# Final block: output projection, third layer norm and router logits unrolled into four 512-token passes across the PSUM banks

A Trainium2 kernel in raw Bass, reviewed for correctness before it was run.

## The reference

~~~python
import numpy as np
import jax
import jax.numpy as jnp
def _softmax(x, axis=-1):
    return jax.nn.softmax(x, axis=axis)
def _gelu(x):
    return jax.nn.gelu(x, approximate=True)
def _silu(x):
    return jax.nn.silu(x)
def _sigmoid(x):
    return jax.nn.sigmoid(x)
def _layernorm(x, axis=-1, eps=1e-05):
    m = jnp.mean(x, axis=axis, keepdims=True)
    v = jnp.var(x, axis=axis, keepdims=True)
    return (x - m) / jnp.sqrt(v + eps)
def _scatter_add(tgt, idx, src, axis=0):
    return tgt.at[idx].add(src)
def _segment_sum(src, seg, n):
    return jax.ops.segment_sum(src, seg, n)
kernel_name = 'mk_decoder_preln_d1_seqx_r8_a33182'
def setup_inputs(seed: int=0):
    np.random.seed(seed)
    _w = jnp.asarray
    def _rec_inputs():
        import jax
        import jax.numpy as jnp
        _rk = jax.random.key(seed)
        x = -0.0002928 + 1 * jax.random.normal(jax.random.fold_in(_rk, 1), (8, 256, 128), jnp.float32)
        _lenS = 256 - jax.random.randint(jax.random.fold_in(_rk, 7), (8,), 0, max(1, 256 // 4) + 1, jnp.int32)
        _lenS2 = 1601 - jax.random.randint(jax.random.fold_in(_rk, 8), (8,), 0, max(1, 1601 // 4) + 1, jnp.int32)
        _ctx_1024P = jax.random.normal(jax.random.fold_in(_rk, 11), (8, 16, 128), jnp.float32)
        _ctx_1024c = jax.random.dirichlet(jax.random.fold_in(_rk, 511), 0.3 * jnp.ones((16,), jnp.float32), (8, 1601))
        _ctx_1024t = jnp.einsum('bsk,bkd->bsd', _ctx_1024c, _ctx_1024P)
        _ctx_1024t = _ctx_1024t * jax.lax.rsqrt(jnp.mean(jnp.square(_ctx_1024t)) + 1e-12) * 0.953939
        ctx_1024 = -1.39393e-06 + 0.999914 * (_ctx_1024t + 0.3 * jax.random.normal(jax.random.fold_in(_rk, 611), (8, 1601, 128), jnp.float32))
        return (x, ctx_1024)
    x, ctx_1024 = _rec_inputs()
    def _L0_attn_setup():
        import jax, jax.numpy as jnp
        import numpy as np
        from jax import lax
        D_MODEL = 128
        D_STATE = 64
        HEADDIM = 64
        EXPAND = 2
        D_INNER = EXPAND * D_MODEL
        NHEADS = D_INNER // HEADDIM
        ROPE_FRACTION = min(0.5, HEADDIM / D_STATE)
        ROPE_DIM = int(ROPE_FRACTION * D_STATE)
        key = jax.random.key(seed)
        ks = jax.random.split(key, 8)
        B, L = (2, 256)
        d_in_proj = 2 * D_INNER + 2 * D_STATE + NHEADS
        x = jax.random.normal(ks[0], (B, L, D_MODEL), dtype=jnp.float32)
        W_in = jax.random.normal(ks[1], (D_MODEL, d_in_proj), dtype=jnp.float32) * 0.02
        W_out = jax.random.normal(ks[2], (D_INNER, D_MODEL), dtype=jnp.float32) * 0.02
        dt_bias = jax.random.normal(ks[3], (NHEADS,), dtype=jnp.float32) * 0.1
        A_log = jnp.log(jax.random.uniform(ks[4], (NHEADS,), minval=1.0, maxval=16.0, dtype=jnp.float32))
        D_skip = jnp.ones((NHEADS,), dtype=jnp.float32)
        norm_weight = jnp.ones((D_INNER,), dtype=jnp.float32)
        return {'x': x, 'W_in': W_in, 'W_out': W_out, 'dt_bias': dt_bias, 'A_log': A_log, 'D_skip': D_skip, 'norm_weight': norm_weight}
    _L0_attn_all = _L0_attn_setup()
    _L0_attn_in = {k: v for k, v in _L0_attn_all.items() if k in ('W_in', 'W_out', 'dt_bias', 'A_log', 'D_skip', 'norm_weight')}
    del _L0_attn_all
    def _L0_xattn_setup():
        import jax, jax.numpy as jnp
        import numpy as np
        D_MODEL = 128
        HEADS = 16
        DK = D_MODEL // HEADS
        B, S = (1, 512)
        key = jax.random.key(seed)
        ks = jax.random.split(key, 11)
        sd = 1.0 / np.sqrt(D_MODEL)
        return {'q': jax.random.normal(ks[0], (B, S, D_MODEL), jnp.float32), 'k': jax.random.normal(ks[1], (B, S, D_MODEL), jnp.float32), 'v': jax.random.normal(ks[2], (B, S, D_MODEL), jnp.float32), 'Wq': jax.random.uniform(ks[3], (D_MODEL, D_MODEL), jnp.float32, -sd, sd), 'bq': jax.random.uniform(ks[4], (D_MODEL,), jnp.float32, -sd, sd), 'Wk': jax.random.uniform(ks[5], (D_MODEL, DK), jnp.float32, -sd, sd), 'bk': jax.random.uniform(ks[6], (DK,), jnp.float32, -sd, sd), 'Wv': jax.random.uniform(ks[7], (D_MODEL, DK), jnp.float32, -sd, sd), 'bv': jax.random.uniform(ks[8], (DK,), jnp.float32, -sd, sd), 'Wo': jax.random.uniform(ks[9], (D_MODEL, D_MODEL), jnp.float32, -sd, sd), 'bo': jax.random.uniform(ks[10], (D_MODEL,), jnp.float32, -sd, sd)}
    _L0_xattn_all = _L0_xattn_setup()
    _L0_xattn_in = {k: v for k, v in _L0_xattn_all.items() if k in ('Wq', 'bq', 'Wk', 'bk', 'Wv', 'bv', 'Wo', 'bo')}
    del _L0_xattn_all
    def _L0_ffn_setup():
        import jax, jax.numpy as jnp
        import numpy as np
        TOP_K = 2
        NUM_EXPERTS = 8
        key = jax.random.key(seed)
        ks = jax.random.split(key, 8)
        h, d, ds, E = (128, 64, 128, NUM_EXPERTS)
        s = 1.0 / np.sqrt(h)
        return {'x': jax.random.normal(ks[0], (2, 256, h), jnp.float32), 'router': jax.random.normal(ks[1], (h, E), jnp.float32) * s, 'experts_gate': jax.random.normal(ks[2], (E, h, d), jnp.float32) * s, 'experts_up': jax.random.normal(ks[3], (E, h, d), jnp.float32) * s, 'experts_down': jax.random.normal(ks[4], (E, d, h), jnp.float32) * (1.0 / np.sqrt(d)), 'shared_gate': jax.random.normal(ks[5], (h, ds), jnp.float32) * s, 'shared_up': jax.random.normal(ks[6], (h, ds), jnp.float32) * s, 'shared_down': jax.random.normal(ks[7], (ds, h), jnp.float32) * (1.0 / np.sqrt(ds))}
    _L0_ffn_all = _L0_ffn_setup()
    _L0_ffn_in = {k: v for k, v in _L0_ffn_all.items() if k in ('router', 'experts_gate', 'experts_up', 'experts_down', 'shared_gate', 'shared_up', 'shared_down')}
    del _L0_ffn_all
    return {'x': x, 'ctx_1024': ctx_1024, 'L0_attn_W_in': _L0_attn_in['W_in'], 'L0_attn_W_out': _L0_attn_in['W_out'], 'L0_attn_dt_bias': _L0_attn_in['dt_bias'], 'L0_attn_A_log': _L0_attn_in['A_log'], 'L0_attn_D_skip': _L0_attn_in['D_skip'], 'L0_attn_norm_weight': _L0_attn_in['norm_weight'], 'L0_xattn_Wq': _L0_xattn_in['Wq'], 'L0_xattn_bq': _L0_xattn_in['bq'], 'L0_xattn_Wk': _L0_xattn_in['Wk'], 'L0_xattn_bk': _L0_xattn_in['bk'], 'L0_xattn_Wv': _L0_xattn_in['Wv'], 'L0_xattn_bv': _L0_xattn_in['bv'], 'L0_xattn_Wo': _L0_xattn_in['Wo'], 'L0_xattn_bo': _L0_xattn_in['bo'], 'L0_ffn_router': _L0_ffn_in['router'], 'L0_ffn_experts_gate': _L0_ffn_in['experts_gate'], 'L0_ffn_experts_up': _L0_ffn_in['experts_up'], 'L0_ffn_experts_down': _L0_ffn_in['experts_down'], 'L0_ffn_shared_gate': _L0_ffn_in['shared_gate'], 'L0_ffn_shared_up': _L0_ffn_in['shared_up'], 'L0_ffn_shared_down': _L0_ffn_in['shared_down']}
def reference(x, ctx_1024, L0_attn_W_in, L0_attn_W_out, L0_attn_dt_bias, L0_attn_A_log, L0_attn_D_skip, L0_attn_norm_weight, L0_xattn_Wq, L0_xattn_bq, L0_xattn_Wk, L0_xattn_bk, L0_xattn_Wv, L0_xattn_bv, L0_xattn_Wo, L0_xattn_bo, L0_ffn_router, L0_ffn_experts_gate, L0_ffn_experts_up, L0_ffn_experts_down, L0_ffn_shared_gate, L0_ffn_shared_up, L0_ffn_shared_down):
    import jax
    import jax.numpy as jnp
    def _L0_attn_ref(x, W_in, W_out, dt_bias, A_log, D_skip, norm_weight):
        import jax, jax.numpy as jnp
        import numpy as np
        from jax import lax
        D_MODEL = 128
        D_STATE = 64
        HEADDIM = 64
        EXPAND = 2
        D_INNER = EXPAND * D_MODEL
        NHEADS = D_INNER // HEADDIM
        ROPE_FRACTION = min(0.5, HEADDIM / D_STATE)
        ROPE_DIM = int(ROPE_FRACTION * D_STATE)
        Bsz, L, _ = x.shape
        H, P, N = (NHEADS, HEADDIM, D_STATE)
        pairs = ROPE_DIM // 2
        zxbcdt = x @ W_in
        z = zxbcdt[..., :D_INNER]
        xs = zxbcdt[..., D_INNER:2 * D_INNER].reshape(Bsz, L, H, P)
        Bm = zxbcdt[..., 2 * D_INNER:2 * D_INNER + N]
        Cm = zxbcdt[..., 2 * D_INNER + N:2 * D_INNER + 2 * N]
        dt = jax.nn.softplus(zxbcdt[..., 2 * D_INNER + 2 * N:] + dt_bias)
        decay = jnp.exp(-jnp.exp(A_log) * dt)
        inv_freq = 1.0 / 10000.0 ** (jnp.arange(pairs, dtype=jnp.float32) / pairs)
        angle = dt[..., None] * inv_freq
        cos, sin = (jnp.cos(angle), jnp.sin(angle))
        def step(h, inp):
            dt_t, dec_t, B_t, C_t, x_t, cos_t, sin_t = inp
            hr = h[:, :, :ROPE_DIM, :].reshape(Bsz, H, pairs, 2, P)
            h1, h2 = (hr[..., 0, :], hr[..., 1, :])
            c, s = (cos_t[..., None], sin_t[..., None])
            rot = jnp.stack([c * h1 - s * h2, s * h1 + c * h2], axis=-2)
            h_rot = jnp.concatenate([rot.reshape(Bsz, H, ROPE_DIM, P), h[:, :, ROPE_DIM:, :]], axis=2)
            h_new = dec_t[..., None, None] * h_rot + dt_t[..., None, None] * B_t[:, None, :, None] * x_t[:, :, None, :]
            y_t = jnp.einsum('bhnp,bn->bhp', h_new, C_t)
            return (h_new, y_t)
        h0 = jnp.zeros((Bsz, H, N, P), x.dtype)
        lfirst = lambda a: jnp.moveaxis(a, 1, 0)
        inputs = (lfirst(dt), lfirst(decay), lfirst(Bm), lfirst(Cm), lfirst(xs), lfirst(cos), lfirst(sin))
        _, ys = lax.scan(step, h0, inputs)
        y = jnp.moveaxis(ys, 0, 1) + D_skip[None, None, :, None] * xs
        y = y.reshape(Bsz, L, D_INNER)
        y = y * jax.nn.silu(z)
        y = y * lax.rsqrt(jnp.mean(y * y, axis=-1, keepdims=True) + 1e-05) * norm_weight
        return y @ W_out
    def _L0_xattn_ref(q, k, v, Wq, bq, Wk, bk, Wv, bv, Wo, bo):
        import jax, jax.numpy as jnp
        import numpy as np
        D_MODEL = 128
        HEADS = 16
        DK = D_MODEL // HEADS
        B, S = (1, 512)
        b, s, d = q.shape
        qp = (q @ Wq + bq).reshape(b, s, HEADS, DK).transpose(0, 2, 1, 3)
        kp = k @ Wk + bk
        vp = v @ Wv + bv
        scores = jnp.einsum('bhqd,bkd->bhqk', qp, kp)
        attn = jax.nn.softmax(scores, axis=-1)
        out = jnp.einsum('bhqk,bkd->bhqd', attn, vp)
        out = out.transpose(0, 2, 1, 3).reshape(b, s, d)
        return out @ Wo + bo
    def _L0_ffn_ref(x, router, experts_gate, experts_up, experts_down, shared_gate, shared_up, shared_down):
        import jax, jax.numpy as jnp
        import numpy as np
        TOP_K = 2
        NUM_EXPERTS = 8
        b, s, h = x.shape
        E = router.shape[1]
        shared_act = jax.nn.silu(jnp.einsum('bsh,hd->bsd', x, shared_gate))
        shared_up_out = jnp.einsum('bsh,hd->bsd', x, shared_up)
        shared_out = jnp.einsum('bsd,dh->bsh', shared_act * shared_up_out, shared_down)
        router_probs = jax.nn.softmax(jnp.einsum('bsh,he->bse', x, router), axis=-1)
        topk_probs, topk_idx = jax.lax.top_k(router_probs, TOP_K)
        coef = jnp.sum(jax.nn.one_hot(topk_idx, E, dtype=x.dtype) * topk_probs[..., None], axis=2)
        coef = coef.reshape(b * s, E)
        x_flat = x.reshape(b * s, h)
        gate = jnp.einsum('th,ehd->etd', x_flat, experts_gate)
        up = jnp.einsum('th,ehd->etd', x_flat, experts_up)
        expert_out = jnp.einsum('etd,edh->eth', jax.nn.silu(gate) * up, experts_down)
        routed = jnp.einsum('eth,te->th', expert_out, coef)
        return routed.reshape(b, s, h) + shared_out
    x = x + _L0_attn_ref(_layernorm(x, axis=-1), L0_attn_W_in, L0_attn_W_out, L0_attn_dt_bias, L0_attn_A_log, L0_attn_D_skip, L0_attn_norm_weight)
    x = x + _L0_xattn_ref(_layernorm(x, axis=-1), ctx_1024, ctx_1024, L0_xattn_Wq, L0_xattn_bq, L0_xattn_Wk, L0_xattn_bk, L0_xattn_Wv, L0_xattn_bv, L0_xattn_Wo, L0_xattn_bo)
    x = x + _L0_ffn_ref(_layernorm(x, axis=-1), L0_ffn_router, L0_ffn_experts_gate, L0_ffn_experts_up, L0_ffn_experts_down, L0_ffn_shared_gate, L0_ffn_shared_up, L0_ffn_shared_down)
    return x
_drawn_inputs = setup_inputs
def setup_inputs(seed=0):
    import zlib
    import numpy as np
    out = dict(_drawn_inputs(seed))
    spreads = {'L0_attn_D_skip': (1.0, 0.2), 'L0_attn_norm_weight': (1.0, 0.2)}
    factors = {'L0_attn_dt_bias': 3.342, 'L0_attn_A_log': 7.841, 'L0_xattn_bq': 4.307, 'L0_xattn_bk': 8.0}
    for name, (base, spread) in spreads.items():
        noise = np.random.default_rng([zlib.crc32(name.encode()), seed]).standard_normal(out[name].shape)
        drawn = base * np.exp(spread * noise) if base else spread * noise
        out[name] = jnp.asarray(drawn.astype(out[name].dtype))
    for name, factor in factors.items():
        out[name] = (out[name] * factor).astype(out[name].dtype)
    return out
~~~

## The kernel before

This version passed the check below.

Parts that the change does not touch are left out, as marked.

~~~python
from contextlib import ExitStack
import numpy as np
import concourse.bass as bass
from concourse import mybir
B, L, D = 8, 256, 128
P = 128
CH = L // P
NT = B * CH
NH, HD, NS = 4, 64, 64
DI = NH * HD
PAIRS = 16
XH, DK = 16, 8
S = 1601
KT = -(-S // P)
SP = KT * P
TAIL = S - (KT - 1) * P
NE, ED, SD = 8, 64, 128
HT = (NE * ED + SD) // P
EPS = 1e-5
PARTS = 3
QK = PARTS * PARTS * DK
MROW = 96
GH = XH // 2
GC = GH * L
NB = GC // 512
NQ = GC // P
SPANS = 4
SPAN = -(-S // SPANS)
LOGCAP = 200.0
ROUND = 1.5 * 2.0 ** 23
TWO_PI_HI = float(np.float32(6.28125))
TWO_PI_LO = float(np.float32(2 * np.pi - 6.28125))
PI = float(np.nextafter(np.float32(np.pi), np.float32(0)))
SCRATCH = 18200
CST_IDENT, CST_GT, CST_LE, CST_FREQ, CST_RANK, CST_SEL, CST_W = 0, 128, 256, 384, 400, 408, 408 + 4 * 128
def shape_constants():
# ... lines 37 to 42 left out
    c[:, CST_FREQ:CST_FREQ + PAIRS] = freq.astype(np.float32)
    c[:, CST_RANK:CST_RANK + NE] = NE - np.arange(NE)
    for k in range(HT - 1):
        for row in range(PARTS * NE):
            e = row % NE
            if e // 2 == k:
                at = CST_SEL + k * P + (e % 2) * ED
                c[row, at:at + ED] = 1.0
    return c
class Steps:
    def __init__(self, eng, sem, index=0, per=0, settle=None):
        self.eng, self.sem, self.base, self.per, self.k, self.settle = eng, sem, index * per, per, 0, settle
    def __call__(self, ins):
        self.k += 1
        ins.then_inc(self.sem, 1)
        self.eng.wait_ge(self.sem, self.base + self.k)
        if self.settle:
            self.settle(self.eng)
    def end(self):
        assert self.k == self.per, (self.sem, self.k, self.per)
PRIME = 2
PRIMED = (("projected", 2), ("z_saved", 2), ("bcd_saved", 2), ("xnT_saved", 0), ("xn_turned", 0), ("ctxT_saved", 4),
          ("kv_made", 0), ("kv_turned", 0), ("k_stacked", 0), ("ks_turned", 2), ("ks_saved", 2),
          ("b_rotated", 0), ("b_plain", 0), ("c_ready", 0), ("dtx_made", 0), ("seg_made", 2), ("btt_made", 0),
          ("btt_saved", 0), ("ctt_made", 0), ("ctt_saved", 0), ("seg_summed", 2), ("decays_made", 2),
          ("products_made", 2), ("mixed", 2), ("state_made", 0), ("state_saved", 0), ("y_made", 0), ("y_read", 0),
          ("y_gated", 0), ("yt_made", 0), ("yt_saved", 0), ("mix_out", 0), ("raw_saved", 0), ("squared", 0),
          ("q_stacked", 4), ("keys_max", 0), ("keys_exp", 0), ("values_ready", 0), ("unit_made", SPANS), ("unit_taken", SPANS), ("max_split", 0), ("max_turned", 0),
          ("max_saved", 0), ("max_stacked", 0), ("scored", 2), ("powered", 2), ("summed", 2), ("sums_saved", 0),
          ("sums_turned", 0), ("heads_out", 0),
          ("on_copied", 0), ("on_turned", 0), ("onT_saved", 0), ("o_made", 0), ("x2_made", 0), ("xn3_made", 0),
          ("x3_turned", 0), ("x3_saved", 0), ("lg_made", 0), ("lg_saved", 0), ("gate_made", 2), ("gate_used", 2),
          ("up_made", 2), ("up_used", 2), ("down_made", 0), ("out_made", 0))
TOP_SHIFT = 2
EB = 2
FINAL = 2
POOL_STEPS, MIX_STEPS, SQUARE_STEPS, MAX_STEPS = 8, 5, 1, 4
N_SMALL = 21
LN_STEPS, MID_E, MID_U, MID_DT, MID_CUM, K_STEPS = 5, 2, 3, 11, 15, 4
def layer_norm_sums(step, X, XC, SQ, st):
    ALU, AX = mybir.AluOpType, mybir.AxisListType
    v = step.eng
    step(v.reduce_sum(st[:, 0, :], X, axis=AX.X))
    step(v.tensor_scalar(st[:, 0, :], st[:, 0, :], -1.0 / D, None, ALU.mult))
    step(v.tensor_tensor(XC, X, bc(st[:, 0, :], 2, D), ALU.add))
    step(v.tensor_tensor(SQ, XC, XC, ALU.mult))
    step(v.reduce_sum(st[:, 1, :], SQ, axis=AX.X))
def bc(ap, axis, n):
    v = ap.unsqueeze(axis)
    shape = list(v.shape)
    shape[axis] = n
    return v.to_broadcast(shape)
def build(nc, x, ctx_1024, W_in, W_out, dt_bias, A_log, D_skip, norm_weight, Wq, bq, Wk, bk, Wv, bv, Wo, bo,
          router, e_gate, e_up, e_down, s_gate, s_up, s_down, consts, out):
    f32, bf16 = mybir.dt.float32, mybir.dt.bfloat16
    ALU, ACT, AX = mybir.AluOpType, mybir.ActivationFunctionType, mybir.AxisListType
    ds = bass.ds
    es = ExitStack()
    with es:
        def sb(name, shape, dt=f32):
            return es.enter_context(nc.sbuf_tensor(name, shape, dt))
        def sem(name):
            return es.enter_context(nc.semaphore(name))
        X = sb("X", [P, NT, D])
        Z = sb("Z", [P, NT, DI])
        XS = sb("XS", [P, NT, DI])
        BCD = sb("BCD", [P, NT, 2 * NS + NH])
        COS = sb("COS", [P, NT, NH, PAIRS])
        SIN = sb("SIN", [P, NT, NH, PAIRS])
        KSall = sb("KSall", [P, B, SP], bf16)
        Vall = sb("Vall", [P, B, KT, 32])
        ONall = sb("ONall", [P, NT, D])
        CST = sb("CST", [P, CST_W])
        identb = sb("identb", [P, P], bf16)
        selb = sb("selb", [PARTS * NE, HT - 1, P], bf16)
        bigb = sb("bigb", [P, NH, P], bf16)
        Win = sb("Win", [P, 2 * DI + 2 * NS + NH])
# ... lines 120 to 126 left out
        bkvS = sb("bkvS", [P, 1])
        WoS = sb("WoS", [P, D])
        boS = sb("boS", [P, D])
        RT = sb("RT", [P, NE])
        WG = sb("WG", [P, HT * P])
        WU = sb("WU", [P, HT * P])
        WD = sb("WD", [P, HT, D])
        ident = CST[:, CST_IDENT:CST_IDENT + P]
        mask_gt = CST[:, CST_GT:CST_GT + P]
        mask_le = CST[:, CST_LE:CST_LE + P]
        freq = CST[:, CST_FREQ:CST_FREQ + PAIRS]
        rank = CST[:, CST_RANK:CST_RANK + NE]
        st = sb("st", [P, 4, NT])
        DT = sb("DT", [P, 2, NT, NH])
        CUM = sb("CUM", [P, 2, NT, NH])
        EC = sb("EC", [P, NT, NH])
        tm = sb("tm", [P, 6, NT * NH])
        rs = sb("rs", [P, 3, NT])
        SCR = sb("SCR", [P, SCRATCH])
        taken = [0]
        def scr(shape, dt=f32):
# ... lines 148 to 151 left out
            if dt == bf16:
                v = v.bitcast(bf16)
            if len(shape) == 2:
                v = v.rearrange("p (a b) -> p a b", b=shape[1])
            if len(shape) == 3:
                v = v.rearrange("p (a b c) -> p a b c", b=shape[1], c=shape[2])
            return v
        XC = scr([NT, D])
        SQ = scr([NT, D])
        CTX = [scr([KT, D]) for _ in range(2)]
        CTXT = scr([2048])
        xns = scr([CH, D])
        xnT = scr([CH, P])
        KVT = scr([512])
        KF = scr([16, DK])
        KR = scr([16, DK])
        KPt = [scr([16, DK], bf16) for _ in range(PARTS)]
        KST = scr([16, P], bf16)
        first_top = taken[0]
        ANG = CTX[0][:, 0:8, :].rearrange("p a b -> p (a b)").rearrange("p (n h i) -> p n h i", n=NT, h=NH)
        TR = CTX[1][:, 0:8, :].rearrange("p a b -> p (a b)").rearrange("p (n h i) -> p n h i", n=NT, h=NH)
        T2 = CTXT[:, 0:1024].rearrange("p (n h i) -> p n h i", n=NT, h=NH)
        taken[0] = 2 * NT * D
        BT = [scr([CH, NH, NS]) for _ in range(2)]
        CT = [scr([CH, NH, NS]) for _ in range(2)]
        CE = [scr([NH, NS]) for _ in range(2)]
        BTT = [scr([CH * 2, P]) for _ in range(2)]
        CTZ = [scr([CH, NH, P]) for _ in range(2)]
        LM = [scr([CH, NH, P]) for _ in range(2)]
        dtx = [scr([CH, NH, HD]) for _ in range(2)]
        dtxe = [scr([NH, HD]) for _ in range(2)]
        SR = [scr([NH, P]) for _ in range(CH)]
# ... lines 184 to 187 left out
        CET = scr([2, P])
        HZ = scr([NH, HD])
        Y = scr([CH, DI])
        YT = scr([CH * 2, P])
# ... lines 192 to 195 left out
        QF = scr([512])
        QP = scr([PARTS, B * L], bf16)
# ... lines 198 to 201 left out
        PE_ = scr([EB, NB, 512])
        KSb = [scr([SP], bf16) for _ in range(2)]
        Vc = [scr([KT, 32]) for _ in range(2)]
        NMX = scr([SPANS, NQ])
        NM = scr([NQ])
        NR = scr([NQ])
        MP = scr([PARTS, NQ], bf16)
        MT = scr([P], bf16)
        OT = scr([512])
# ... lines 211 to 213 left out
        SG = Z[:, 8:12, :].rearrange("p a b -> p (a b)").rearrange("p (a b) -> p a b", b=512)
# ... lines 215 to 217 left out
        CP = T8[:, 768:768 + 256].bitcast(bf16).rearrange("p (n e) -> p n e", e=32)
        red = T8[:, 1024:1024 + 16]
        rcp = T8[:, 1040:1040 + 16]
        CR = T8[:, 1056:1056 + 128].rearrange("p (n e) -> p n e", e=NE)
        CTs = Z[:, 12:16, :].rearrange("p a b -> p (a b)")[0:PARTS * NE, :].bitcast(bf16)
        PS = es.enter_context(nc.psum_tensor("PS", [P, 8, 512], f32))
        UNIT, RING, ACC, AUX = 0, 4, 6, 7
        sems = {}
        def S_(name):
            if name not in sems:
                sems[name] = es.enter_context(nc.semaphore(name))
# ... lines 229 to 232 left out
        with nc.Block() as block:
# ... lines 234 to 246 left out
            def _(dve):
                for p in primed[3::4]:
                    dve.sem_inc(p, PRIME)
        def settle(eng):
            eng.sem_inc(S_("settled"), 1)
        q_dram = nc.dram_tensor("q_parts", (XH, PARTS, DK, B * L), bf16, kind="Internal").ap()
# ... lines 253 to 260 left out
        with nc.Block() as block:
# ... lines 262 to 278 left out
            def _(sp):
# ... lines 280 to 283 left out
                def load_context(b, half):
                    main = ctx_1024[:, 0:(KT - 1) * P, :].rearrange("b (p j) d -> p b j d", p=P)
                    tail = ctx_1024[:, (KT - 1) * P:S, :].rearrange("b p d -> p b d")
                    sp.dma_start(CTX[half][:, 0:KT - 1, :].unsqueeze(1), main[:, ds(b, 1)]).then_inc(ctx_in[half], 16)
                    sp.dma_start(CTX[half][0:TAIL, KT - 1:KT, :], tail[:, ds(b, 1)]).then_inc(ctx_in[half], 16)
                load_context(0, 0)
                small = [(WkvS[:, 0:DK], Wk), (WkvS[:, DK:2 * DK], Wv)]
# ... lines 291 to 305 left out
                for k, (gate, up) in enumerate(((e_gate, e_up),)):
                    for to, what in ((WG, gate), (WU, up)):
                        sp.dma_start(to[:, 0:NE * ED].rearrange("p (e d) -> p e d", e=NE),
                                     what.rearrange("e h d -> h e d")).then_inc(w_set, 16)
                sp.dma_start(WG[:, NE * ED:], s_gate).then_inc(w_set, 16)
                sp.dma_start(WU[:, NE * ED:], s_up).then_inc(w_set, 16)
                sp.dma_start(WD[:, 0:HT - 1, :], e_down.rearrange("(k e) d h -> (e d) k h", e=2)).then_inc(w_set, 16)
                sp.dma_start(WD[:, HT - 1, :], s_down).then_inc(w_set, 16)
# ... lines 314 to 338 left out
            def _(act):
# ... lines 340 to 344 left out
                with act.Fori(0, B // 2) as i:
                    for half in range(2):
# ... lines 347 to 351 left out
                        for c in range(CH):
# ... lines 353 to 355 left out
                            nc.scalar.copy(Z[:, n, :], bank(1 + 2 * c)[:, 0:DI].unsqueeze(1))
                            nc.scalar.copy(XS[:, n, :], bank(1 + 2 * c)[:, DI:2 * DI].unsqueeze(1)).then_inc(z_saved[c], 1)
                        if half == 0:
                            act.wait_ge(w_set, 16 * N_SMALL)
# ... lines 360 to 363 left out
                        settle(act)
                        nc.scalar.copy(KSall[:, ds(b, 1), 0:8 * P], bankb(7).unsqueeze(1)).then_inc(ks_saved[0], 1)
                m = Steps(act, mid_act)
                act.wait_ge(mid_vec, MID_E)
# ... lines 368 to 378 left out
            def _(dve):
                dve.wait_ge(c_in, 16)
                nc.vector.tensor_copy(identb[:, :], ident)
                nc.vector.tensor_copy(selb[:, :, :], CST[0:PARTS * NE, CST_SEL:CST_SEL + (HT - 1) * P]
                                      .rearrange("p (k r) -> p k r", k=HT - 1))
                nc.vector.tensor_scalar(bigb[:, :, :], bc(mask_gt, 1, NH), 30000.0, None, ALU.mult).then_inc(consts_cast, 1)
                dve.wait_ge(x_in, 16)
                v = Steps(dve, ln_vec)
# ... lines 387 to 389 left out
                with dve.Fori(0, B // 2) as i:
                    for half in range(2):
                        b = 2 * i + half
                        dve.wait_ge(xn_turned, PRIME + b)
                        n = ds(2 * b, CH)
                        nc.vector.tensor_tensor(xns[:, :, :], XC[:, n, :], bc(st[:, 3, n], 2, D), ALU.mult).then_inc(xn_made, 1)
                        def keep_ctxT(q, n):
                            dve.wait_ge(ctx_turned[q], b + 1)
# ... lines 398 to 456 left out
                CV = CUM[:, :, :, :].rearrange("p k (b c) h -> p k b c h", c=2)
# ... lines 458 to 478 left out
            def _(pe):
# ... lines 480 to 483 left out
                with pe.Fori(0, B // 2) as i:
                    for half in range(2):
# ... lines 486 to 494 left out
                        def project(c):
# ... lines 496 to 499 left out
                            nc.tensor.matmul(bank(2 + 2 * c)[:, 0:2 * NS + NH], xnT[:, c, :], Win[:, 2 * DI:],
                                             start=True, stop=True).then_inc(projected[c], 1)
                        pe.wait_ge(xn_made, b + 1)
                        pe.wait_ge(xnT_saved, PRIME + b)
# ... lines 504 to 540 left out
        with nc.Block() as block:
# ... lines 542 to 553 left out
            B_TURN, C_TURN, SEG, PRODUCTS, STATE, OUTPUT = 0, 1, 2, 4, 6, 7
# ... lines 555 to 573 left out
            def _(pool):
# ... lines 575 to 579 left out
                def mixer(b, h):
# ... lines 581 to 585 left out
                    settle(pool)
                    nc.gpsimd.tensor_copy(BT[h][:, :, :, PAIRS * 2:], bc(Bp, 2, NH)).then_inc(b_plain, 1)
                    pool.wait_ge(ctt_made, PRIME + b - 1)
                    settle(pool)
# ... lines 590 to 604 left out
            def _(act):
                def save_btt(b, h):
                    act.wait_ge(btt_made, PRIME + b + 1)
                    act.wait_ge(products_made[1], PRIME + b - 1)
                    nc.scalar.copy(BTT[h], bank(B_TURN).rearrange("p (a t) -> p a t", t=P)).then_inc(btt_saved, 1)
                def save_ctt(b, h):
                    act.wait_ge(ctt_made, PRIME + b + 1)
# ... lines 612 to 614 left out
                    nc.scalar.copy(z[0:64, :, :, 0, :], v[0:64])
                    nc.scalar.copy(z[64:P, :, :, 1, :], v[64:P]).then_inc(ctt_saved, 1)
                def make_decays(b, h, c):
                    act.wait_ge(seg_summed[c], PRIME + b + 1)
# ... lines 619 to 638 left out
                def save_yt(b):
                    act.wait_ge(yt_made, PRIME + b + 1)
                    act.wait_ge(mix_out, PRIME + b)
                    nc.scalar.copy(YT, bank(B_TURN).rearrange("p (a t) -> p a t", t=P)).then_inc(yt_saved, 1)
                def ahead(b, h):
                    save_btt(b, h)
# ... lines 645 to 663 left out
            def _(dve):
# ... lines 665 to 673 left out
                def make_seg(b, c):
                    dve.wait_ge(seg_summed[c], PRIME + b)
                    settle(dve)
                    adt = DT[:, 1, ds(2 * b + c, 1), :].rearrange("p n h -> p (n h)")
                    nc.vector.tensor_tensor(SR[c], bc(mask_le, 1, NH), bc(adt, 2, P), ALU.mult).then_inc(seg_made[c], 1)
                def mix(b, h, c):
                    dve.wait_ge(decays_made[c], PRIME + b + 1)
# ... lines 681 to 683 left out
                def gate_y(b):
# ... lines 685 to 692 left out
                    dve.wait_ge(y_made, PRIME + b + 1)
                    nc.vector.tensor_tensor(Y, Y, bank(OUTPUT).rearrange("p (c e) -> p c e", c=CH), ALU.add).then_inc(y_read, 1)
                    dve.wait_ge(y_read, PRIME + b + 1)
                    nc.vector.tensor_tensor(Y, Y, Z[:, n, :], ALU.mult).then_inc(y_gated, 1)
                def keep_raw(b):
# ... lines 698 to 701 left out
                    nc.vector.tensor_copy(rs[:, 0, n], rms)
                    nc.vector.tensor_copy(XC[:, n, :], bank(C_TURN)[:, 0:L].rearrange("p (c d) -> p c d", c=CH)).then_inc(raw_saved, 1)
                def body(b, h, last=False):
                    if not last:
# ... lines 706 to 819 left out
        TB = 512
        with nc.Block() as block:
# ... lines 822 to 826 left out
            def _(sp):
                for r in blocks:
                    sp.wait_ge(q_parts_made, r + 1)
                    for i in range(PARTS):
                        sp.dma_start(q_dram[:, i, :, r * TB:(r + 1) * TB], QP[:, i, r * TB:(r + 1) * TB]).then_inc(q_in_dram, 16)
                sp.wait_ge(q_in_dram, 16 * PARTS * len(blocks))
            @block.gpsimd
            def _(pool):
# ... lines 835 to 841 left out
            def _(act):
# ... lines 843 to 849 left out
                for r in blocks:
                    act.wait_ge(normed_turned, r + 1)
                    nc.scalar.copy(xqT[:, r * TB:(r + 1) * TB], bank(r)).then_inc(normed_saved, 1)
            @block.vector
            def _(dve):
# ... lines 855 to 860 left out
                for r in blocks:
                    n = slice(4 * r, 4 * r + 4)
                    nc.vector.tensor_tensor(XC[:, n, :], XC[:, n, :], bc(st[:, 3, n], 2, D), ALU.mult).then_inc(normed, 1)
                m = Steps(dve, q_steps)
                for r in blocks:
# ... lines 866 to 874 left out
            def _(pe):
# ... lines 876 to 880 left out
                for r in blocks:
                    pe.wait_ge(normed_saved, r + 1)
                    nc.tensor.matmul(bank(4 + r), WqS[:, :], xqT[:, r * TB:(r + 1) * TB], start=True, stop=True).then_inc(q_made, 1)
        with nc.Block() as block:
            q_stacked = [[S_(f"q_stacked{2 * par + g}") for g in range(2)] for par in range(2)]
# ... lines 886 to 907 left out
            def _(sp):
# ... lines 909 to 916 left out
                def stack_maxima(b, g, par):
                    sp.wait_ge(max_saved, PRIME + 2 * b + g + 1)
                    sp.dma_start(Qg[par][g][MROW:MROW + PARTS, :].rearrange("i (q t) -> i q t", q=NQ), MT[0:PARTS * NQ, :])\
                        .then_inc(max_stacked, 16)
                def body(b, par, last=False, queries=True):
                    stack_maxima(b, 1, par)
                    if queries:
# ... lines 924 to 939 left out
            def _(act):
                def save_maxima(b, g):
                    act.wait_ge(max_turned, PRIME + 2 * b + g + 1)
                    act.wait_ge(max_stacked, PRIME + 16 * (2 * b + g))
                    nc.scalar.copy(MT[0:PARTS * NQ, :], bankb(AUX)[0:PARTS * NQ, 0:P]).then_inc(max_saved, 1)
                def exponentials(b, g, kt):
                    for j in range(NB):
# ... lines 947 to 1018 left out
            def _(pool):
# ... lines 1020 to 1025 left out
                def keys_for_exp(b, par):
                    pool.wait_ge(scored[1], PRIME + score_fill(b - 1, 0, 0, 0))
                    settle(pool)
                    nc.gpsimd.tensor_copy(KSb[par], KSall[:, ds(b, 1), :].rearrange("p b s -> p (b s)")).then_inc(keys_exp, 1)
                def values(b, par):
                    for r in range(2):
                        pool.wait_ge(summed[r], PRIME + KT * (b - 1))
                    settle(pool)
                    nc.gpsimd.tensor_copy(Vc[par], Vall[:, ds(b, 1), :, :].rearrange("p b k e -> p (b k) e")).then_inc(values_ready, 1)
                def copies(b, par):
                    keys_for_max(b)
# ... lines 1037 to 1039 left out
                nc.gpsimd.tensor_copy(Vc[0], Vall[:, 0, :, :]).then_inc(values_ready, 1)
                with pool.Fori(0, B // 2 - 1) as i:
                    for k in range(2):
                        copies(2 * i + 1 + k, 1 - k)
                copies(B - 1, 1)
            @block.tensor
            def _(pe):
                def fill_unit(b, g, par, turn, u):
                    qt, k = u // SPANS, u % SPANS
                    pe.wait_ge(unit_taken[k], PRIME + (2 * b + g) * NQ + qt)
                    if u == 0:
                        pe.wait_ge(q_stacked[par][g], PRIME + 16 * PARTS * (turn + 1))
                        if g == 0:
                            pe.wait_ge(keys_max, PRIME + b)
                    at = min(k * SPAN, S - SPAN)
                    nc.tensor.matmul(bank(UNIT + k)[:, 0:SPAN], Qg[par][g][:, qt * P:(qt + 1) * P], KSa[:, at:at + SPAN],
                                     start=True, stop=True).then_inc(unit_made[k], 1)
                def turn_maxima(b, g):
                    pe.wait_ge(heads_out, PRIME + 2 * b + g - 1)
                    pe.wait_ge(max_split, PRIME + 2 * b + g + 1)
                    settle(pe)
                    nc.tensor.transpose(bankb(AUX)[0:PARTS * NQ, 0:P], MP.rearrange("p i q -> p (i q)"), identb[:, :])\
                        .then_inc(max_turned, 1)
                def score(b, g, par, kt, j):
# ... lines 1064 to 1068 left out
                    nc.tensor.matmul(bank(RING + j % 2), KSb[par][:, kt * P:(kt + 1) * P], Qg[par][g][:, j * 512:(j + 1) * 512],
                                     start=True, stop=True).then_inc(scored[j % 2], 1)
                def weigh(b, g, par, kt):
                    for r in range(2):
# ... lines 1073 to 1081 left out
                def finish(b, g):
                    pe.wait_ge(max_saved, PRIME + 2 * b + g + 2)
                    pe.wait_ge(sums_saved, PRIME + 2 * b + g + 1)
                    for s in range(4):
                        last = nc.tensor.transpose(bank(AUX)[:, s * P:(s + 1) * P], OT[:, s * P:(s + 1) * P], ident)
                    last.then_inc(sums_turned, 1)
                def body(b, par, turn, first=False, last=False):
                    for g in range(2):
# ... lines 1090 to 1092 left out
                        for kt in range(KT):
# ... lines 1094 to 1109 left out
                            score(b, g, par, kt, 3)
                            maxima(5, len(todo))
                            if kt == 1 and (g or not first):
                                finish(*((b, 0) if g else (b - 1, 1)))
                            if kt == KT - FINAL and more:
                                turn_maxima(*after)
                for u in range(SPANS * NQ):
                    fill_unit(0, 0, 0, 0, u)
                turn_maxima(0, 0)
                body(0, 0, 0, first=True)
                with pe.Fori(0, B // 2 - 1) as i:
                    for k in range(2):
                        body(2 * i + 1 + k, 1 - k, i + k)
                body(B - 1, 1, B // 2 - 1, last=True)
                weigh(B - 1, 1, 1, KT - 1)
                pe.wait_ge(sums_saved, PRIME + 2 * B)
                pe.wait_ge(heads_out, PRIME + 2 * B - 1)
                for s in range(4):
                    last = nc.tensor.transpose(bank(AUX)[:, s * P:(s + 1) * P], OT[:, s * P:(s + 1) * P], ident)
                last.then_inc(sums_turned, 1)
        with nc.Block() as block:
            copied, on_turned, onT_saved, o_made, x2_made = (S_(n) for n in ("on_copied", "on_turned", "onT_saved", "o_made", "x2_made"))
            bias_added = S_("bias_added")
            ln3_vec, ln3_act = S_("ln3_vec"), S_("ln3_act")
            xn3_made, x3_turned, x3_saved, lg_made, lg_saved = (S_(n) for n in ("xn3_made", "x3_turned", "x3_saved", "lg_made", "lg_saved"))
            top_steps, lg_exp, coef_split, coef_turned, coef_saved = (S_(n) for n in ("top_steps", "lg_exp", "coef_split", "coef_turned", "coef_saved"))
            gate_made = [S_("gate_made0"), S_("gate_made1")]
            gate_used = [S_("gate_used0"), S_("gate_used1")]
            up_made = [S_("up_made0"), S_("up_made1")]
            up_used = [S_("up_used0"), S_("up_used1")]
            gated, down_made, out_made, stored = S_("gated"), S_("down_made"), S_("out_made"), S_("stored")
            fills = [len(range(par, HT, 2)) for par in range(2)]
            def count(q, k):
                return fills[k % 2] * q + k // 2
            @block.sync
            def _(sp):
                o = out.rearrange("b (c p) d -> p (b c) d", p=P)
                with sp.Fori(0, NT * P // TB) as q:
                    sp.wait_ge(out_made, PRIME + q + 1)
                    sp.dma_start(o[:, ds(4 * q, 4), :], X[:, ds(4 * q, 4), :]).then_inc(stored, 16)
                sp.wait_ge(stored, 16 * (NT * P // TB))
            @block.scalar
            def _(act):
                with act.Fori(0, B) as b:
                    act.wait_ge(on_turned, PRIME + b)
                    settle(act)
                    nc.scalar.copy(xns[:, :, :], ONall[:, ds(2 * b, CH), :]).then_inc(copied, 1)
                    act.wait_ge(on_turned, PRIME + b + 1)
                    act.wait_ge(o_made, PRIME + b)
                    nc.scalar.copy(xnT[:, :, :], bank(0)[:, 0:CH * P].rearrange("p (c t) -> p c t", c=CH)).then_inc(onT_saved, 1)
                act.wait_ge(ln3_vec, LN_STEPS)
                a = Steps(act, ln3_act)
                a(nc.scalar.activation(st[:, 2, :], st[:, 1, :], ACT.Ln, bias=eps[:, :], scale=1.0 / D))
                a(nc.scalar.activation(st[:, 3, :], st[:, 2, :], ACT.Exp, scale=-0.5))
                with act.Fori(0, B) as b:
                    act.wait_ge(x3_turned, PRIME + b + 1)
                    act.wait_ge(lg_made, PRIME + b)
                    settle(act)
                    v = bank(2)[:, 0:L]
                    nc.scalar.copy(X3T[:, ds(L * b, L)], v)
                    nc.scalar.copy(xnT.rearrange("p c t -> p (c t)"), v).then_inc(x3_saved, 1)
                act.wait_ge(top_steps, TOP_SHIFT)
                nc.scalar.activation(SH, SH, ACT.Exp).then_inc(lg_exp, 1)
                act.wait_ge(coef_turned, 2)
                nc.scalar.copy(CTs[:, :].rearrange("p (k t) -> p k t", k=2),
                               PS[0:PARTS * NE, 4:6, :].bitcast(bf16)).then_inc(coef_saved, 1)
                with act.Fori(0, NT * P // TB) as q:
                    for k in range(HT):
                        act.wait_ge(gate_made[k % 2], PRIME + count(q, k) + 1)
                        act.wait_ge(up_used[k % 2], PRIME + count(q, k))
                        nc.scalar.activation(SG[:, k % 2, :], bank(k % 2), ACT.Silu).then_inc(gate_used[k % 2], 1)
            @block.vector
            def _(dve):
                nc.vector.tensor_tensor(X[:, :, :], X[:, :, :], bc(boS[:, :], 1, NT), ALU.add).then_inc(bias_added, 1)
                dve.wait_ge(bias_added, 1)
                with dve.Fori(0, B) as b:
                    dve.wait_ge(o_made, PRIME + b + 1)
                    settle(dve)
                    n = ds(2 * b, CH)
                    nc.vector.tensor_tensor(X[:, n, :], X[:, n, :], bank(1)[:, 0:L].rearrange("p (c d) -> p c d", c=CH), ALU.add)\
                        .then_inc(x2_made, 1)
                dve.wait_ge(x2_made, PRIME + B)
                v = Steps(dve, ln3_vec)
                layer_norm_sums(v, X[:, :, :], XC, SQ, st)
                dve.wait_ge(ln3_act, 2)
                with dve.Fori(0, B) as b:
                    dve.wait_ge(x3_turned, PRIME + b)
                    settle(dve)
                    n = ds(2 * b, CH)
                    nc.vector.tensor_tensor(xns[:, :, :], XC[:, n, :], bc(st[:, 3, n], 2, D), ALU.mult).then_inc(xn3_made, 1)
                    dve.wait_ge(lg_made, PRIME + b + 1)
                    settle(dve)
                    nc.vector.tensor_copy(LG[:, n, :], bank(3)[:, 0:CH * NE].rearrange("p (c e) -> p c e", c=CH)).then_inc(lg_saved, 1)
                t = Steps(dve, top_steps)
                dve.wait_ge(lg_saved, PRIME + B)
                t(nc.vector.tensor_reduce(red, LG, axis=AX.X, op=ALU.max))
                t(nc.vector.tensor_tensor(SH, LG, bc(red, 2, NE), ALU.subtract))
                assert t.k == TOP_SHIFT
                dve.wait_ge(lg_exp, 1)
                t(nc.vector.reduce_sum(red, SH, axis=AX.X))
                t(nc.vector.reciprocal(rcp, red))
                t(nc.vector.tensor_tensor(PB, SH, bc(rcp, 2, NE), ALU.mult))
                t(nc.vector.tensor_copy(SH, PB))
                for picked in (S1, S2_):
                    t(nc.vector.tensor_reduce(red, SH, axis=AX.X, op=ALU.max))
                    t(nc.vector.tensor_tensor(KY, SH, bc(red, 2, NE), ALU.is_equal))
                    t(nc.vector.tensor_tensor(KY, KY, bc(rank, 1, NT), ALU.mult))
                    t(nc.vector.tensor_reduce(red, KY, axis=AX.X, op=ALU.max))
                    t(nc.vector.tensor_tensor(picked, KY, bc(red, 2, NE), ALU.is_equal))
                    t(nc.vector.scalar_tensor_tensor(SH, picked, -2.0, SH, ALU.mult, ALU.add))
                t(nc.vector.tensor_tensor(S1, S1, S2_, ALU.add))
                t(nc.vector.tensor_tensor(CR, PB, S1, ALU.mult))
                part = [CP[:, :, i * NE:(i + 1) * NE] for i in range(PARTS)]
                t(nc.vector.tensor_copy(part[0], CR))
                t(nc.vector.tensor_tensor(CR, CR, part[0], ALU.subtract))
                t(nc.vector.tensor_copy(part[1], CR))
                nc.vector.tensor_tensor(part[2], CR, part[1], ALU.subtract).then_inc(coef_split, 1)
                with dve.Fori(0, NT * P // TB) as q:
                    dve.wait_ge(down_made, PRIME + q)
                    for k in range(HT):
                        par = k % 2
                        dve.wait_ge(gate_used[par], PRIME + count(q, k) + 1)
                        dve.wait_ge(up_made[par], PRIME + count(q, k) + 1)
                        if k < HT - 1:
                            g = Steps(dve, gated, q, HT - 1)
                            g.k = k
                            g(nc.vector.tensor_tensor(Hb[:, k, :], SG[:, par, :], bank(2 + par), ALU.mult))
                            nc.vector.tensor_tensor(Hb[:, k, :], Hb[:, k, :], bank(4 + par), ALU.mult).then_inc(up_used[par], 1)
                        else:
                            nc.vector.tensor_tensor(Hb[:, k, :], SG[:, par, :], bank(2 + par), ALU.mult).then_inc(up_used[par], 1)
                    dve.wait_ge(down_made, PRIME + q + 1)
                    settle(dve)
                    n = ds(4 * q, 4)
                    nc.vector.tensor_tensor(X[:, n, :], X[:, n, :], bank(6).rearrange("p (n d) -> p n d", n=4), ALU.add)\
                        .then_inc(out_made, 1)
            @block.tensor
            def _(pe):
                with pe.Fori(0, B) as b:
                    pe.wait_ge(copied, PRIME + b + 1)
                    pe.wait_ge(onT_saved, PRIME + b)
                    for c in range(CH):
                        last = nc.tensor.transpose(bank(0)[:, c * P:(c + 1) * P], xns[:, c, :], ident)
                    last.then_inc(on_turned, 1)
                    pe.wait_ge(onT_saved, PRIME + b + 1)
                    pe.wait_ge(x2_made, PRIME + b)
                    for c in range(CH):
                        last = nc.tensor.matmul(bank(1)[:, c * D:(c + 1) * D], xnT[:, c, :], WoS[:, :], start=True, stop=True)
                    last.then_inc(o_made, 1)
                with pe.Fori(0, B) as b:
                    pe.wait_ge(xn3_made, PRIME + b + 1)
                    pe.wait_ge(x3_saved, PRIME + b)
                    for c in range(CH):
                        last = nc.tensor.transpose(bank(2)[:, c * P:(c + 1) * P], xns[:, c, :], ident)
                    last.then_inc(x3_turned, 1)
                    pe.wait_ge(x3_saved, PRIME + b + 1)
                    pe.wait_ge(lg_saved, PRIME + b)
                    for c in range(CH):
                        last = nc.tensor.matmul(bank(3)[:, c * NE:(c + 1) * NE], xnT[:, c, :], RT[:, :], start=True, stop=True)
                    last.then_inc(lg_made, 1)
                pe.wait_ge(coef_split, 1)
                for n in range(NT):
                    last = nc.tensor.transpose(bankb(4 + n // 8)[0:PARTS * NE, (n % 8) * P:(n % 8 + 1) * P],
                                               CP[:, n, 0:PARTS * NE], identb[:, :])
                    if n % 8 == 7:
                        last.then_inc(coef_turned, 1)
                pe.wait_ge(coef_saved, 1)
                with pe.Fori(0, NT * P // TB) as q:
                    tok = ds(TB * q, TB)
                    for k in range(HT):
                        par = k % 2
                        pe.wait_ge(gate_used[par], PRIME + count(q, k))
                        nc.tensor.matmul(bank(par), WG[:, k * P:(k + 1) * P], X3T[:, tok], start=True, stop=True)\
                            .then_inc(gate_made[par], 1)
                        pe.wait_ge(up_used[par], PRIME + count(q, k))
                        last = nc.tensor.matmul(bank(2 + par), WU[:, k * P:(k + 1) * P], X3T[:, tok], start=True, stop=True)
                        if k < HT - 1:
                            last = nc.tensor.matmul(bank(4 + par), selb[:, k, :], CTs[:, tok], start=True, stop=True)
                        last.then_inc(up_made[par], 1)
                    for par in range(2):
                        pe.wait_ge(up_used[par], PRIME + fills[par] * (q + 1))
                    pe.wait_ge(out_made, PRIME + q)
                    for t in range(TB // P):
                        for k in range(HT):
                            last = nc.tensor.matmul(bank(6)[:, t * D:(t + 1) * D], Hb[:, k, t * P:(t + 1) * P], WD[:, k, :],
                                                    start=k == 0, stop=k == HT - 1)
                    last.then_inc(down_made, 1)
def kernel(**inputs):
# ... lines 1297 to 1305 left out
    for name in names + ["shape_constants"]:
        a = np.ascontiguousarray(inputs[name] if name in inputs else shape_constants())
        arrays[f"in_{name}"] = a
        args.append(nc.dram_tensor(f"in_{name}", a.shape, mybir.dt.from_np(a.dtype), kind="ExternalInput").ap())
    out = nc.dram_tensor("out_0", (B, L, D), mybir.dt.float32, kind="ExternalOutput").ap()
# ... lines 1311 to 1314 left out
~~~

## The change

The output projection, the third layer norm's transposes and the router logits ran as eight-trip device loops, one batch row per trip, passing through the small buffers `xns` and `xnT` and through one PSUM bank each. The change unrolls them into four static passes of 512 tokens. PE transposes straight out of `ONall` and `XC` into banks 0 to 3, ACT copies whole banks into `X3T`, and the projection goes to banks 4 to 7. All router logits collect in bank 7 and leave in one copy, which becomes the first of the top-k steps. The semaphores involved count from zero, so they leave the primed list, and two of them disappear.

~~~diff
--- before.py
+++ after.py
@@ -69,12 +69,11 @@
           ("y_gated", 0), ("yt_made", 0), ("yt_saved", 0), ("mix_out", 0), ("raw_saved", 0), ("squared", 0),
           ("q_stacked", 4), ("keys_max", 0), ("keys_exp", 0), ("values_ready", 0), ("unit_made", SPANS), ("unit_taken", SPANS), ("max_split", 0), ("max_turned", 0),
           ("max_saved", 0), ("max_stacked", 0), ("scored", 2), ("powered", 2), ("summed", 2), ("sums_saved", 0),
           ("sums_turned", 0), ("heads_out", 0),
-          ("on_copied", 0), ("on_turned", 0), ("onT_saved", 0), ("o_made", 0), ("x2_made", 0), ("xn3_made", 0),
-          ("x3_turned", 0), ("x3_saved", 0), ("lg_made", 0), ("lg_saved", 0), ("gate_made", 2), ("gate_used", 2),
+          ("gate_made", 2), ("gate_used", 2),
           ("up_made", 2), ("up_used", 2), ("down_made", 0), ("out_made", 0))
-TOP_SHIFT = 2
+TOP_SHIFT = 3
 EB = 2
 FINAL = 2
 POOL_STEPS, MIX_STEPS, SQUARE_STEPS, MAX_STEPS = 8, 5, 1, 4
 N_SMALL = 21
@@ -1127,12 +1126,12 @@
                 for s in range(4):
                     last = nc.tensor.transpose(bank(AUX)[:, s * P:(s + 1) * P], OT[:, s * P:(s + 1) * P], ident)
                 last.then_inc(sums_turned, 1)
         with nc.Block() as block:
-            copied, on_turned, onT_saved, o_made, x2_made = (S_(n) for n in ("on_copied", "on_turned", "onT_saved", "o_made", "x2_made"))
+            on_turned, onT_saved, o_made, x2_made = (S_(n) for n in ("on_turned", "onT_saved", "o_made", "x2_made"))
             bias_added = S_("bias_added")
             ln3_vec, ln3_act = S_("ln3_vec"), S_("ln3_act")
-            xn3_made, x3_turned, x3_saved, lg_made, lg_saved = (S_(n) for n in ("xn3_made", "x3_turned", "x3_saved", "lg_made", "lg_saved"))
+            xn3_made, x3_turned, x3_saved, lg_made = (S_(n) for n in ("xn3_made", "x3_turned", "x3_saved", "lg_made"))
             top_steps, lg_exp, coef_split, coef_turned, coef_saved = (S_(n) for n in ("top_steps", "lg_exp", "coef_split", "coef_turned", "coef_saved"))
             gate_made = [S_("gate_made0"), S_("gate_made1")]
             gate_used = [S_("gate_used0"), S_("gate_used1")]
             up_made = [S_("up_made0"), S_("up_made1")]
@@ -1149,26 +1148,18 @@
                     sp.dma_start(o[:, ds(4 * q, 4), :], X[:, ds(4 * q, 4), :]).then_inc(stored, 16)
                 sp.wait_ge(stored, 16 * (NT * P // TB))
             @block.scalar
             def _(act):
-                with act.Fori(0, B) as b:
-                    act.wait_ge(on_turned, PRIME + b)
-                    settle(act)
-                    nc.scalar.copy(xns[:, :, :], ONall[:, ds(2 * b, CH), :]).then_inc(copied, 1)
-                    act.wait_ge(on_turned, PRIME + b + 1)
-                    act.wait_ge(o_made, PRIME + b)
-                    nc.scalar.copy(xnT[:, :, :], bank(0)[:, 0:CH * P].rearrange("p (c t) -> p c t", c=CH)).then_inc(onT_saved, 1)
+                for r in blocks:
+                    act.wait_ge(on_turned, r + 1)
+                    nc.scalar.copy(X3T[:, r * TB:(r + 1) * TB], bank(r)).then_inc(onT_saved, 1)
                 act.wait_ge(ln3_vec, LN_STEPS)
                 a = Steps(act, ln3_act)
                 a(nc.scalar.activation(st[:, 2, :], st[:, 1, :], ACT.Ln, bias=eps[:, :], scale=1.0 / D))
                 a(nc.scalar.activation(st[:, 3, :], st[:, 2, :], ACT.Exp, scale=-0.5))
-                with act.Fori(0, B) as b:
-                    act.wait_ge(x3_turned, PRIME + b + 1)
-                    act.wait_ge(lg_made, PRIME + b)
-                    settle(act)
-                    v = bank(2)[:, 0:L]
-                    nc.scalar.copy(X3T[:, ds(L * b, L)], v)
-                    nc.scalar.copy(xnT.rearrange("p c t -> p (c t)"), v).then_inc(x3_saved, 1)
+                for r in blocks:
+                    act.wait_ge(x3_turned, r + 1)
+                    nc.scalar.copy(X3T[:, r * TB:(r + 1) * TB], bank(r)).then_inc(x3_saved, 1)
                 act.wait_ge(top_steps, TOP_SHIFT)
                 nc.scalar.activation(SH, SH, ACT.Exp).then_inc(lg_exp, 1)
                 act.wait_ge(coef_turned, 2)
                 nc.scalar.copy(CTs[:, :].rearrange("p (k t) -> p k t", k=2),
@@ -1181,28 +1172,23 @@
             @block.vector
             def _(dve):
                 nc.vector.tensor_tensor(X[:, :, :], X[:, :, :], bc(boS[:, :], 1, NT), ALU.add).then_inc(bias_added, 1)
                 dve.wait_ge(bias_added, 1)
-                with dve.Fori(0, B) as b:
-                    dve.wait_ge(o_made, PRIME + b + 1)
-                    settle(dve)
-                    n = ds(2 * b, CH)
-                    nc.vector.tensor_tensor(X[:, n, :], X[:, n, :], bank(1)[:, 0:L].rearrange("p (c d) -> p c d", c=CH), ALU.add)\
+                for r in blocks:
+                    n = slice(4 * r, 4 * r + 4)
+                    dve.wait_ge(o_made, r + 1)
+                    nc.vector.tensor_tensor(X[:, n, :], X[:, n, :], bank(4 + r).rearrange("p (n d) -> p n d", n=4), ALU.add)\
                         .then_inc(x2_made, 1)
-                dve.wait_ge(x2_made, PRIME + B)
+                dve.wait_ge(x2_made, len(blocks))
                 v = Steps(dve, ln3_vec)
                 layer_norm_sums(v, X[:, :, :], XC, SQ, st)
                 dve.wait_ge(ln3_act, 2)
-                with dve.Fori(0, B) as b:
-                    dve.wait_ge(x3_turned, PRIME + b)
-                    settle(dve)
-                    n = ds(2 * b, CH)
-                    nc.vector.tensor_tensor(xns[:, :, :], XC[:, n, :], bc(st[:, 3, n], 2, D), ALU.mult).then_inc(xn3_made, 1)
-                    dve.wait_ge(lg_made, PRIME + b + 1)
-                    settle(dve)
-                    nc.vector.tensor_copy(LG[:, n, :], bank(3)[:, 0:CH * NE].rearrange("p (c e) -> p c e", c=CH)).then_inc(lg_saved, 1)
+                for r in blocks:
+                    n = slice(4 * r, 4 * r + 4)
+                    nc.vector.tensor_tensor(XC[:, n, :], XC[:, n, :], bc(st[:, 3, n], 2, D), ALU.mult).then_inc(xn3_made, 1)
                 t = Steps(dve, top_steps)
-                dve.wait_ge(lg_saved, PRIME + B)
+                dve.wait_ge(lg_made, 1)
+                t(nc.vector.tensor_copy(LG, bank(7)[:, 0:NT * NE].rearrange("p (n e) -> p n e", e=NE)))
                 t(nc.vector.tensor_reduce(red, LG, axis=AX.X, op=ALU.max))
                 t(nc.vector.tensor_tensor(SH, LG, bc(red, 2, NE), ALU.subtract))
                 assert t.k == TOP_SHIFT
                 dve.wait_ge(lg_exp, 1)
@@ -1243,30 +1229,29 @@
                     nc.vector.tensor_tensor(X[:, n, :], X[:, n, :], bank(6).rearrange("p (n d) -> p n d", n=4), ALU.add)\
                         .then_inc(out_made, 1)
             @block.tensor
             def _(pe):
-                with pe.Fori(0, B) as b:
-                    pe.wait_ge(copied, PRIME + b + 1)
-                    pe.wait_ge(onT_saved, PRIME + b)
-                    for c in range(CH):
-                        last = nc.tensor.transpose(bank(0)[:, c * P:(c + 1) * P], xns[:, c, :], ident)
+                for r in blocks:
+                    for t in range(TB // P):
+                        last = nc.tensor.transpose(bank(r)[:, t * P:(t + 1) * P], ONall[:, 4 * r + t, :], ident)
                     last.then_inc(on_turned, 1)
-                    pe.wait_ge(onT_saved, PRIME + b + 1)
-                    pe.wait_ge(x2_made, PRIME + b)
-                    for c in range(CH):
-                        last = nc.tensor.matmul(bank(1)[:, c * D:(c + 1) * D], xnT[:, c, :], WoS[:, :], start=True, stop=True)
+                for r in blocks:
+                    pe.wait_ge(onT_saved, r + 1)
+                    for t in range(TB // P):
+                        at = r * TB + t * P
+                        last = nc.tensor.matmul(bank(4 + r)[:, t * P:(t + 1) * P], X3T[:, at:at + P], WoS[:, :], start=True, stop=True)
                     last.then_inc(o_made, 1)
-                with pe.Fori(0, B) as b:
-                    pe.wait_ge(xn3_made, PRIME + b + 1)
-                    pe.wait_ge(x3_saved, PRIME + b)
-                    for c in range(CH):
-                        last = nc.tensor.transpose(bank(2)[:, c * P:(c + 1) * P], xns[:, c, :], ident)
+                for r in blocks:
+                    pe.wait_ge(xn3_made, r + 1)
+                    for t in range(TB // P):
+                        last = nc.tensor.transpose(bank(r)[:, t * P:(t + 1) * P], XC[:, 4 * r + t, :], ident)
                     last.then_inc(x3_turned, 1)
-                    pe.wait_ge(x3_saved, PRIME + b + 1)
-                    pe.wait_ge(lg_saved, PRIME + b)
-                    for c in range(CH):
-                        last = nc.tensor.matmul(bank(3)[:, c * NE:(c + 1) * NE], xnT[:, c, :], RT[:, :], start=True, stop=True)
-                    last.then_inc(lg_made, 1)
+                for r in blocks:
+                    pe.wait_ge(x3_saved, r + 1)
+                    for t in range(TB // P):
+                        n = 4 * r + t
+                        last = nc.tensor.matmul(bank(7)[:, n * NE:(n + 1) * NE], X3T[:, n * P:(n + 1) * P], RT[:, :], start=True, stop=True)
+                last.then_inc(lg_made, 1)
                 pe.wait_ge(coef_split, 1)
                 for n in range(NT):
                     last = nc.tensor.transpose(bankb(4 + n // 8)[0:PARTS * NE, (n % 8) * P:(n % 8 + 1) * P],
                                                CP[:, n, 0:PARTS * NE], identb[:, :])
~~~

## The check

The check is the build for the chip, then a run in the instruction-level simulator with its race detector on. The run must end, and the outputs must be finite and agree with the reference within bounds. The ways it can end:

A. it passes
B. a data race: two accesses to the same memory (SBUF, PSUM or DRAM) that nothing orders, a PSUM bank conflict among them
C. a semaphore race: a wait that different increments can meet, or an increment or clear that is not ordered with a wait and can change what the wait sees
D. deadlock or hang: instructions wait on each other for ever, whether the build finds the cycle, the simulator stops, or the run times out
E. NaN or inf turns up in an output or on the way
F. wrong values: finite, but they differ from the reference by more than the check allows
G. a read of memory that was never written or still holds another tile's data, or an access out of bounds
H. the build refuses the kernel: no space, an operand or instruction that the hardware rules do not allow, or a check of the builder such as low-precision accumulation
I. the chip stops the program with an error

## The review, before the run

`blocks` is not shown being defined. The query block uses it with `bank(r)`, `bank(4 + r)` and `TB = 512`, and 2048 tokens make four passes, so banks 0 to 7 are all in range.

**Semaphore counts.** All ten names of the old loops leave `PRIMED`, and no remaining wait on the eight survivors uses `PRIME`.
- `on_turned`, `onT_saved`, `o_made`, `x2_made`, `xn3_made`, `x3_turned` and `x3_saved` each get four increments from one engine. Their waits are `r + 1`, or `len(blocks)` for `x2_made`.
- `last.then_inc(lg_made, 1)` stands outside the `r` loop, so it fires once, against `dve.wait_ge(lg_made, 1)`.
- `top_steps` is now copy, reduce, subtract. That makes 3, matching `TOP_SHIFT = 3`, the assert and ACT's wait.
- `copied` and `lg_saved` have no user left in this block.

**Progress.** PE's first transposes wait for nothing. The chain then runs ACT `onT_saved`, PE `o_made`, DVE `x2_made`, the norm between DVE and ACT, PE `x3_turned`, ACT `x3_saved`, PE `lg_made`, DVE. There is no cycle.

**Banks 0 to 3.** PE writes them in the `ONall` pass and again in the `XC` pass. Between the two, PE has passed `wait_ge(onT_saved, 4)`, so ACT's reads are finished. The gate and up matmuls reuse these banks after `wait_ge(x3_saved, 4)`. While PE fills bank r+1, ACT reads bank r, a different bank.

**Banks 4 to 7.** DVE reads bank 4+r after `o_made >= r + 1`. Bank 7 is rewritten with logits only after PE has passed `xn3_made`, which DVE raises after `wait_ge(x2_made, 4)`. Banks 4 and 5 (coefficients) and bank 6 (down projection) come later on the same chain. Every slice of the output projection and of the logits is its own `start=True, stop=True` matmul, so clearing the written bits of a whole bank breaks no accumulation there.

**`X3T`, used twice.** This is the place that deserves the least trust, because its definition is hidden and it is now written earlier.
- Projection pass: ACT writes block r after `on_turned`, and PE reads it after `onT_saved`.
- Second write: ACT's copies follow `ln3_vec`, hence `x2_made = 4`, hence all projection matmuls.
- If `X3T` shares memory with `ONall` or `XC`, block r covers exactly rows 4r to 4r+3. PE has finished reading those before the turn semaphore fires.
- If it shares with `SQ`, the norm writes `SQ` only after the projection has finished with `X3T`.
- If it sits in the free part of `Z`, the gate values there are dead after the mixer.

**`XC` in place.** The scaling follows `ln3_act >= 2` and the waited steps of `layer_norm_sums`. PE reads block r after `xn3_made >= r + 1`, while DVE writes later, disjoint blocks. The query block scales `XC` with the same instruction.

**Block entry.** PE now reads `ONall` and writes banks 0 to 3 with no wait of its own, so it relies on the barrier between blocks. The old ACT copy of `ONall` waited only on an already primed `on_turned`, so it relied on that barrier too.

**Layout.** Tile 4r+t lands in columns `r * TB + t * P`, the old token order. `X3T` as stationary operand gives [token, D] for `WoS` and [token, 8] for `RT`. Logits at `n * NE` match the rearrange into `LG`; 16 × 8 = 128 columns fit the bank. The gate matmul already pairs `X3T` with fp32 `WG`, so the dtype should suit `RT`.

**Numerics.** The fp32 products are the same as before. No new uninitialised read appears, since all 512 columns of each copied bank and all 128 logit columns are written first.

A 91%, B 3%, C 1%, D 1%, E 0.5%, F 1.5%, G 1%, H 0.8%, I 0.2%.
Forecast: A.

## The result

The version passed the check.

## Which parts matter

Each of these was run through the same check:

- the change without its part at lines 1164 to 1170 (from `with act.Fori(0, B) as b:`) of the kernel before: deadlocked ("DeadlockException: Deadlock detected! / simulate(): machine quiescent with 43 timeline(s) still parked — deadlock: /   core 0 I-7582: parked on SemWait { wait: SyncWait { sync_type: semaphore, id: 242, ant_name: Some("lg_made"), wait_mode: sem_ge_reg, wait_value: None, wait_reg: Some("Activation_tmp_7579") }, receive_overhead_ns: 4 }")

## Why

The change replaces eight-trip loops that counted from a primed value of 2 with four straight passes that count from 0. The riskiest places are the counts, the second use of the PSUM banks and the two uses of `X3T`.

**Counts.** All ten names leave `PRIMED`, so each remaining wait has to lose its `PRIME` as well. Seven of the eight surviving semaphores get four increments and are waited on with `r + 1`, or `len(blocks)` for `x2_made`. `last.then_inc(lg_made, 1)` stands outside its `r` loop and fires once, against `dve.wait_ge(lg_made, 1)`.

The run with a part left out shows how tightly this is coupled. There ACT kept its old second loop while everything else changed. In code order, ACT reaches `act.wait_ge(lg_made, PRIME + b)` before the copy that raises `x3_saved`. Its wait before that, `x3_turned` at 3, can pass, because PE now does all four transpose passes without waiting for `x3_saved`.

On the first trip ACT therefore asks for `lg_made` at 2, from an unprimed semaphore that PE raises once. PE meanwhile sits at `pe.wait_ge(x3_saved, r + 1)`, which stands before its only `lg_made` increment. ACT waits for PE and PE waits for ACT, and even without the cycle `lg_made` could never pass 1. The simulator names the `lg_made` wait, which agrees.

**Banks 0 to 3.** PE writes them twice. Before the second pass it has gone through `pe.wait_ge(onT_saved, r + 1)` up to 4, so all of ACT's first copies are done. The gate and up matmuls come after `x3_saved` has reached 4.

**Banks 4 to 7.** DVE drains bank 4+r after `o_made`. The logits go to `bank(7)`, which is free by then: PE has passed `xn3_made`, and DVE raises that only after `dve.wait_ge(x2_made, len(blocks))`. Had the logits stayed in bank 3, the first of them would need only `x3_saved` at 1, while bank 3 could still hold transposes that ACT had not copied (not run).

**`X3T`.** It holds the turned attention output first and the turned normalised rows later. ACT's second copies stand after `act.wait_ge(ln3_vec, LN_STEPS)`. DVE starts those steps only after `x2_made` is 4, which needs every `o_made`, hence every projection matmul. Moving that `ln3_vec` wait below the second copies would also take away the wait for the values of `st`, but the copies would still be held by `x3_turned` (not run).

**`XC`.** It is now scaled in place, and PE reads it directly after `xn3_made`. `layer_norm_sums` waits after each step, and the scale factors are covered by `dve.wait_ge(ln3_act, 2)`.

**Top-k steps.** The copy of the logits is now the first counted step, so `TOP_SHIFT` is 3. Left at 2, `assert t.k == TOP_SHIFT` would have stopped the build (not run).

**Values.** Every projection and logit product in the changed passes is its own `start=True, stop=True` matmul, so clearing the written bits of a bank harms no open sum. Tile `4 * r + t` keeps the old token order.

The evidence does not settle what `X3T` and `LG` share memory with, since their definitions are left out. The pass shows that no conflict was found there. No other part was taken out singly, so the bank and buffer orderings rest on reading and on the one pass.

## On a chip

The Trainium skill's page on ScalarE activation tables describes activation functions as table fits, each with an error bound (400 ULP for `exp`), and nothing shown says whether the simulator reproduces them. Two nearly equal experts in the top-2 choice could therefore be picked differently on a chip. No chip run is shown, for values or for timing.

## The review in hindsight

The forecast was right. The step that the run with a part left out bears on is the count: "All ten names of the old loops leave `PRIMED`, and no remaining wait on the eight survivors uses `PRIME`." The run with ACT's old loop kept is the failure this step guards against: waits still offset by `PRIME` on semaphores that are no longer primed.

The chain written out under "Progress" was also sound. It places ACT's `x3_saved` before PE's `lg_made`, the order that the old wait on `lg_made` would have turned round.

The bank argument named the right order for bank 7, through `xn3_made` back to `x2_made`. It did not say why the logits could no longer use bank 3, which would have made the choice of bank plainer. That is a small omission. The remaining doubt went to `X3T`, whose definition is left out, and the cases worked through there all closed.

## What to carry to other kernels

When semaphores stop being primed, go over every wait on them on every engine: one wait that keeps the old offset can ask for more than will ever be counted, as ACT's `lg_made` wait did in the run that kept its old loop. When a loop with a hand-back on every trip becomes straight passes, look also for waits that made sense only per trip, because the increment may now come after all passes. When several passes fill different PSUM banks at once, check that the next product goes to a bank already drained. The Trainium skill's PSUM page asks for guards by bank and quadrant, not by address.
